# Ordering of the row-statistics buffer on the Vector engine in the two LayerNorm stages (first_moments and residual)

A Trainium2 kernel in raw Bass, reviewed for correctness before it was run.

## The reference

~~~python
import numpy as np
import jax
import jax.numpy as jnp
def _softmax(x, axis=-1):
    return jax.nn.softmax(x, axis=axis)
def _gelu(x):
    return jax.nn.gelu(x, approximate=True)
def _silu(x):
    return jax.nn.silu(x)
def _sigmoid(x):
    return jax.nn.sigmoid(x)
def _layernorm(x, axis=-1, eps=1e-05):
    m = jnp.mean(x, axis=axis, keepdims=True)
    v = jnp.var(x, axis=axis, keepdims=True)
    return (x - m) / jnp.sqrt(v + eps)
def _scatter_add(tgt, idx, src, axis=0):
    return tgt.at[idx].add(src)
def _segment_sum(src, seg, n):
    return jax.ops.segment_sum(src, seg, n)
kernel_name = 'mk_flamingo_gated_d1_seqx_r4_a3a7af'
def setup_inputs(seed: int=0):
    np.random.seed(seed)
    _w = jnp.asarray
    def _rec_inputs():
        import jax
        import jax.numpy as jnp
        _rk = jax.random.key(seed)
        x = 2.818e-05 + 1 * jax.random.normal(jax.random.fold_in(_rk, 1), (16, 256, 256), jnp.float32)
        _lenS = 256 - jax.random.randint(jax.random.fold_in(_rk, 7), (16,), 0, max(1, 256 // 4) + 1, jnp.int32)
        _lenS2 = 256 - jax.random.randint(jax.random.fold_in(_rk, 8), (16,), 0, max(1, 256 // 4) + 1, jnp.int32)
        _ctx_1024P = jax.random.normal(jax.random.fold_in(_rk, 11), (16, 16, 256), jnp.float32)
        _ctx_1024c = jax.random.dirichlet(jax.random.fold_in(_rk, 511), 0.3 * jnp.ones((16,), jnp.float32), (16, 256))
        _ctx_1024t = jnp.einsum('bsk,bkd->bsd', _ctx_1024c, _ctx_1024P)
        _ctx_1024t = _ctx_1024t * jax.lax.rsqrt(jnp.mean(jnp.square(_ctx_1024t)) + 1e-12) * 0.953939
        ctx_1024 = 7.22013e-05 + 1.00017 * (_ctx_1024t + 0.3 * jax.random.normal(jax.random.fold_in(_rk, 611), (16, 256, 256), jnp.float32))
        _g = jax.random.normal(jax.random.fold_in(_rk, 9001), (2, 1), jnp.float32)
        _g = jnp.sign(_g) * jnp.maximum(jnp.abs(_g), 1.0) + (_g == 0) * 1.0
        g_xattn = _g[0]
        g_ffn = _g[1]
        return (x, ctx_1024, g_xattn, g_ffn)
    x, ctx_1024, g_xattn, g_ffn = _rec_inputs()
    def _L0_xattn_setup():
        import jax, jax.numpy as jnp
        import numpy as np
        INPUT_SIZE = 256
        HIDDEN_SIZE = 256
        key = jax.random.key(seed)
        kq, kc, k1, k2, k3 = jax.random.split(key, 5)
        B, LQ, LC = (8, 256, 512)
        q = jax.random.normal(kq, (B, LQ, INPUT_SIZE), dtype=jnp.float32)
        c = jax.random.normal(kc, (B, LC, INPUT_SIZE), dtype=jnp.float32)
        s = 1.0 / np.sqrt(INPUT_SIZE)
        wq = jax.random.normal(k1, (INPUT_SIZE, HIDDEN_SIZE), dtype=jnp.float32) * s
        wk = jax.random.normal(k2, (INPUT_SIZE, HIDDEN_SIZE), dtype=jnp.float32) * s
        wv = jax.random.normal(k3, (INPUT_SIZE, HIDDEN_SIZE), dtype=jnp.float32) * s
        return {'q': q, 'c': c, 'wq': wq, 'wk': wk, 'wv': wv}
    _L0_xattn_all = _L0_xattn_setup()
    _L0_xattn_in = {k: v for k, v in _L0_xattn_all.items() if k in ('wq', 'wk', 'wv')}
    del _L0_xattn_all
    def _L0_ffn_setup():
        import jax, jax.numpy as jnp
        import numpy as np
        TOP_K = 2
        key = jax.random.key(seed)
        ks = jax.random.split(key, 5)
        B, S, D, H, E = (2, 512, 256, 704, 8)
        x = jax.random.normal(ks[0], (B, S, D), dtype=jnp.float32)
        Wg = jax.random.normal(ks[1], (E, D), dtype=jnp.float32) * 0.02
        W1 = jax.random.normal(ks[2], (E, H, D), dtype=jnp.float32) * 0.02
        W2 = jax.random.normal(ks[3], (E, H, D), dtype=jnp.float32) * 0.02
        W3 = jax.random.normal(ks[4], (E, D, H), dtype=jnp.float32) * 0.02
        return {'x': x, 'Wg': Wg, 'W1': W1, 'W2': W2, 'W3': W3}
    _L0_ffn_all = _L0_ffn_setup()
    _L0_ffn_in = {k: v for k, v in _L0_ffn_all.items() if k in ('Wg', 'W1', 'W2', 'W3')}
    del _L0_ffn_all
    return {'x': x, 'ctx_1024': ctx_1024, 'g_xattn': g_xattn, 'g_ffn': g_ffn, 'L0_xattn_wq': _L0_xattn_in['wq'], 'L0_xattn_wk': _L0_xattn_in['wk'], 'L0_xattn_wv': _L0_xattn_in['wv'], 'L0_ffn_Wg': _L0_ffn_in['Wg'], 'L0_ffn_W1': _L0_ffn_in['W1'], 'L0_ffn_W2': _L0_ffn_in['W2'], 'L0_ffn_W3': _L0_ffn_in['W3']}
def reference(x, ctx_1024, g_xattn, g_ffn, L0_xattn_wq, L0_xattn_wk, L0_xattn_wv, L0_ffn_Wg, L0_ffn_W1, L0_ffn_W2, L0_ffn_W3):
    import jax
    import jax.numpy as jnp
    def _L0_xattn_ref(q, c, wq, wk, wv):
        import jax, jax.numpy as jnp
        import numpy as np
        INPUT_SIZE = 256
        HIDDEN_SIZE = 256
        Q = jnp.einsum('bld,dh->blh', c, wq)
        K = jnp.einsum('bld,dh->blh', q, wk)
        V = jnp.einsum('bld,dh->blh', q, wv)
        attn = jnp.einsum('bch,bqh->bcq', Q, K)
        attn = jax.nn.softmax(attn, axis=2)
        out = jnp.einsum('bcq,bqh->bch', attn, V)
        return out
    def _L0_ffn_ref(x, Wg, W1, W2, W3):
        import jax, jax.numpy as jnp
        import numpy as np
        TOP_K = 2
        B, S, D = x.shape
        E = Wg.shape[0]
        xt = x.reshape(B * S, D)
        scores = xt @ Wg.T
        topk_scores, topk_idx = jax.lax.top_k(scores, TOP_K)
        gate = jax.nn.silu(jnp.einsum('td,ehd->teh', xt, W1))
        up = jnp.einsum('td,ehd->teh', xt, W2)
        y = jnp.einsum('teh,edh->ted', gate * up, W3)
        onehot = jax.nn.one_hot(topk_idx, E, dtype=x.dtype)
        w = jnp.einsum('tke,tk->te', onehot, topk_scores)
        out = jnp.einsum('te,ted->td', w, y)
        return out.reshape(B, S, D)
    x = x + jnp.tanh(g_xattn[0]) * _L0_xattn_ref(ctx_1024, _layernorm(x, axis=-1), L0_xattn_wq, L0_xattn_wk, L0_xattn_wv)
    x = x + jnp.tanh(g_ffn[0]) * _L0_ffn_ref(_layernorm(x, axis=-1), L0_ffn_Wg, L0_ffn_W1, L0_ffn_W2, L0_ffn_W3)
    return x
_drawn_inputs = setup_inputs
def setup_inputs(seed=0):
    import zlib
    import numpy as np
    out = dict(_drawn_inputs(seed))
    spreads = {}
    factors = {'L0_ffn_Wg': 5.229, 'L0_ffn_W1': 4.704, 'L0_ffn_W2': 4.632, 'L0_ffn_W3': 4.647}
    for name, (base, spread) in spreads.items():
        noise = np.random.default_rng([zlib.crc32(name.encode()), seed]).standard_normal(out[name].shape)
        drawn = base * np.exp(spread * noise) if base else spread * noise
        out[name] = jnp.asarray(drawn.astype(out[name].dtype))
    for name, factor in factors.items():
        out[name] = (out[name] * factor).astype(out[name].dtype)
    return out
~~~

## The kernel before

This version failed with a data race:

~~~text
RaceCondition: Single-core race (core 0)
WRITE(stats) without proper synchronization with prior op READ(stats) which is DVE instruction #7, but this WRITE is only synchronized with DVE instructions through #6.
Prior Instruction I-6806 : DVE BNStatsAggregate wait:S[s_st1]>=1 out=[dt.float32@mv1_set:[[8, 128], [1, 2]]] in=[dt.float32@stats_set:[[24, 128], [1, 6]]] 
Current Instruction I-6809 : DVE BNStats wait:S[s_x_1]>=16 out=[dt.float32@stats_set:[[24, 128], [1, 6]]] in=[dt.float32@xa_set+512:[[4096, 128], [1, 256]]] 
~~~

Parts that the change does not touch are left out, as marked.

~~~python
from contextlib import ExitStack
import numpy as np
import concourse.bass as bass
from concourse import mybir
ALU = mybir.AluOpType
ACT = mybir.ActivationFunctionType
F32 = mybir.dt.float32
BF16 = mybir.dt.bfloat16
F16 = mybir.dt.float16
I32 = mybir.dt.int32
U32 = mybir.dt.uint32
AX_X = mybir.AxisListType.X
P = 128
EPS = 1e-5
TOP_K = 2
ONE = 1 << 23
XN_EXP = 11
def gated_cross_attention_and_experts(nc, x, ctxT, g_xattn, g_ffn, wqT, wkT, wv, WgT, W1T, W2T, W3T, out):
    B, S, D = x.shape
    E = WgT.shape[1]
    H = W3T.shape[0]
    T = B * S
    KD = D // P
    KT = S // P
    NT = T // P
    KF = H // P
    HL = H - KF * P
    KH = KF + 1
    KM = 2 * KF + 1
    HM = KF * P
    HB = H // 2
    HEAD = 31
    ROW = D + 16
    W_AT, ID_AT = D, D + E
    RING = 8
    REGION = T + P
    MOE_TILES = (TOP_K * T + E * (P - 1)) // P
    BANK = 512
    ARENA = 6656
    COUNTED = B - 6
    ROWS = 4
    EARLY = 16
    LATE = MOE_TILES - EARLY
    PEELED = 12
# ... lines 45 to 48 left out
    PARTS = [(0, 0), (1, 0), (0, 1)]
    CONSTS = 2
    UNROLL = 8
# ... lines 52 to 58 left out
    xs = nc.dram_tensor("rows_by_expert", (E * REGION, ROW), F32, kind="Internal").ap()
    with ExitStack() as ctx:
        def sb(name, shape, dt=F32):
            return ctx.enter_context(nc.sbuf_tensor(name, shape, dt))
        def sem(name):
            return ctx.enter_context(nc.semaphore(name))
        psum = ctx.enter_context(nc.psum_tensor("psum", [P, 8, BANK], F32))
        bank = [psum[:, i, :] for i in range(8)]
        arena = ctx.enter_context(nc.sbuf_tensor("arena", [P, ARENA], F32))
# ... lines 68 to 203 left out
        s_st2 = sem("s_st2")
        s_mv1 = sem("s_mv1")
        s_mv2 = sem("s_mv2")
        s_ve = sem("s_ve")
        s_rstd = sem("s_rstd")
# ... lines 209 to 273 left out
        y_ps = [bank[4 + k][:, 0:D] for k in range(2)]
        def at_least(eng, s, v):
            if not (isinstance(v, int) and v <= 0):
                eng.wait_ge(s, v)
# ... lines 278 to 313 left out
        def _(sp):
# ... lines 315 to 318 left out
            def load_ctx(m):
                at_least(sp, s_v, m - 1)
                sp.dma_start(ctx_s[:, m % 2], ctx_v[m]).then_inc(s_ctx[m % 2], 16)
            def load_w12(m):
                at_least(sp, s_lo12, m - 1)
                sp.dma_start(w12_in[:, m % 2], (W1_v, W2_v)[m % 2][:, :, m // 2, :]).then_inc(s_w12[m % 2], 16)
            def load_w3(e):
                at_least(sp, s_lo3, e)
                sp.dma_start(w3_in[:, 0:KF, :], W3_v[:, :, e, :]).then_inc(s_w3, 16)
                for half in range(2):
# ... lines 329 to 390 left out
        def _(pool):
# ... lines 392 to 415 left out
            def deviations(n):
                k = n % 2
                a, b = (0 if live(n - 2) else KT), (2 * KT if live(n + 1) else KT)
                if live(n - 2):
                    pool.wait_ge(s_mv2, n - 1)
                if live(n + 1):
                    pool.wait_ge(s_mv1, n + 2)
                at_least(pool, s_exp, n)
                if live(n - 2):
                    ins = pool.tensor_scalar(var_eps[:, k, 0:KT], mv2[:, k, :, 1], EPS, 2.0 ** (-2 * XN_EXP), ALU.add, ALU.mult)
# ... lines 426 to 476 left out
        def _(act):
# ... lines 478 to 492 left out
            def norm_rows(m):
                act.wait_ge(s_shift, m + 1)
                at_least(act, s_xn2, m)
                for t in range(KT):
                    ins = act.activation(xn2f[:, t, :], xa[:, x_at(m) + t, :], ACT.Identity,
# ... lines 498 to 502 left out
            def store_rows(m):
                act.wait_ge(s_x2, m + 1)
                at_least(act, s_x2st[m % 2], 16 * (m // 2))
                act.dma_start(out_v[m], xa[:, x_at(m):x_at(m) + KT, :]).then_inc(s_x2st[m % 2], 16)
            def exponents(m):
# ... lines 508 to 513 left out
            def squares(u):
                e = u // 2
                act.wait_ge(s_w12[u % 2], 16 * e + 16)
                at_least(act, s_ssq, u)
                ins = act.activation((w1, w2)[u % 2][0][:, :, e * H:(e + 1) * H].bitcast(BF16), w12_in[:, u % 2], ACT.Square,
                                     accum_out=ssq[:, 0:1])
# ... lines 520 to 556 left out
            def gate(i, u):
                act.wait_ge(s_g, i + 1)
                at_least(act, s_hmul, i)
                act.activation(act_g, g_ps, ACT.Silu, scale=w_unscale[:, 0, bass.ds(expert[u], 1)].bitcast(F32)).then_inc(s_silu, 1)
            def high(i, j, k):
# ... lines 562 to 592 left out
        def _(pe):
            pe.wait_ge(s_wk, 16)
            pe.wait_ge(s_centred, 3)
            for i in range(KD):
                for h in range(KD):
                    ins = pe.matmul(z_ps[:, i, :], wk_t[:, h, i * P:(i + 1) * P], wq_t[:, h, :],
                                    start=(h == 0), stop=(h == KD - 1))
            ins.then_inc(s_qk, 1)
            pe.wait_ge(s_const, CONSTS)
            def turn(dst, src, rows, cols, ident=ident):
                for c in range(cols):
                    for t in range(rows):
                        ins = pe.transpose(dst[:, c, t * P:(t + 1) * P], src[:, t, c * P:(c + 1) * P], ident[:])
                return ins
            def product(dst, left, right):
                for t in range(2):
                    for c in range(2):
                        ins = pe.matmul(dst[:, t, :], left[:, c, t * P:(t + 1) * P], right[:, c, :],
                                        start=(c == 0), stop=(c == 1))
                return ins
            def turn_probs(m):
                pe.wait_ge(s_exp, m + 1)
                at_least(pe, s_pt_copied, m)
                turn(pt_ps, probs, KT, KT).then_inc(s_pt, 1)
            def rank(m):
                pe.wait_ge(s_rcopy, m + 1)
                pe.wait_ge(s_seen1, m + 1)
                pe.matmul(rank_ps, before[:], mask[:].rearrange("p t e -> p (t e)"), start=True, stop=False)
                pe.matmul(rank_ps, ones[:], seen[:, m % 2].rearrange("p t e -> p (t e)"),
                          start=False, stop=True).then_inc(s_rank, 1)
            def values(m):
                pe.wait_ge(s_pt_copied, m + 1)
                pe.wait_ge(s_v_copied, m + 1)
                at_least(pe, s_x2, m)
                product(o_ps, probs_t, v_s[:, m % 2]).then_inc(s_pv, 1)
            def turn_rows(m):
                pe.wait_ge(s_xn2, m + 1)
                at_least(pe, s_t2_copied, m)
                for h in range(2):
                    ins = turn(t2_ps[:, h], xn2r[:, m % ROWS, :, h * D // 2:(h + 1) * D // 2].bitcast(F16), KT, KD, ident16)
                ins.then_inc(s_t2, 1)
            def router(m):
                pe.wait_ge(s_t2_copied, m + 1)
                at_least(pe, s_rcopy, m)
                at_least(pe, s_place, m - 1)
                pe.wait_ge(s_wg, 2)
                for t in range(KT):
                    for q, (a, b) in enumerate(PARTS):
                        for c in range(KD):
                            ins = pe.matmul(rt_ps[:, t * E:(t + 1) * E], xn2_t[:, a, c, t * P:(t + 1) * P], wg[b][:, c, :],
                                            start=(q == 0 and c == 0), stop=(q == 2 and c == KD - 1))
                ins.then_inc(s_rt, 1)
            def count(m):
                pe.wait_ge(s_seen, m)
                pe.matmul(cnt_ps, ones[:], seen[:, m % 2, 0, :], start=True, stop=True).then_inc(s_cnt, 1)
            def weight_sum(u):
                pe.wait_ge(s_sq, u + 1)
                at_least(pe, s_half, u)
                w = 1 + u % 2
                pe.matmul(ssq_ps[:, 0:w], ones_f[:], ssq[:, 0:w], start=True, stop=True).then_inc(s_ssq, 1)
            for n in range(-1, B):
                k = n % 2
                if live(n):
                    if n == 0:
                        pe.wait_ge(s_qk_copied, 1)
                    pe.wait_ge(s_ctx[k], 16 * (n // 2) + 16)
                    at_least(pe, s_z_copied, n)
                    product(z_ps, qk, ctx_s[:, k]).then_inc(s_z, 1)
                    at_least(pe, s_v_copied, n)
                    if n == 0:
                        pe.wait_ge(s_w, 32)
                    product(v_ps, ctx_s[:, k], wv_s).then_inc(s_v, 1)
                if n == 0:
                    pe.wait_ge(s_rt_sq, 1)
                    pe.matmul(rt_ssq_ps, ones_f[:], rt_ssq[:], start=True, stop=True).then_inc(s_rt_ssq, 1)
                if live(n - 3):
                    turn_rows(n - 3)
                if live(n - 1):
                    turn_probs(n - 1)
                if live(n):
                    pe.wait_ge(s_z_copied, n + 1)
                    pe.wait_ge(s_t1_copied, n + 1)
                    product(sc_ps, x_t, z_s).then_inc(s_sc, 1)
                if live(n - 3):
                    router(n - 3)
                if n == COUNTED + 4:
                    count(COUNTED)
                if live(n - 4):
                    rank(n - 4)
                if live(n):
                    weight_sum(n)
                if live(n - 1):
                    values(n - 1)
                if live(n + 1):
                    m = n + 1
                    pe.wait_ge(s_x[m % RING], 16 * (m // RING) + 16)
                    at_least(pe, s_t1_copied, m)
                    turn(t1_ps, xa[:, x_at(m):x_at(m) + KT, :], KT, KD).then_inc(s_t1, 1)
            pe.wait_ge(s_lo12, 2 * E)
            pe.wait_ge(s_map, 1)
            def to_hidden(ps, w, e, k):
                for b in range(2):
                    for q, (x_part, w_part) in enumerate(PARTS):
                        for c in range(KD):
                            ins = pe.matmul(ps[:, b, :], xg_t[:, k, x_part, c, :], w[w_part][:, c, bass.ds(e * H + b * HB, HB)],
                                            start=(q == 0 and c == 0), stop=(q == 2 and c == KD - 1))
                return ins
            held = [pe.alloc_register(f"expert_{u}") for u in range(UNROLL)]
            earlier = [pe.alloc_register(f"expert_before_{u}") for u in range(2)]
            expert = {}
            for u in range(2):
                pe.reg_mov(held[UNROLL - 2 + u], 0)
            def take(i, n):
                for u in range(2):
                    pe.reg_mov(earlier[u], held[UNROLL - 2 + u])
                    expert[u - 2] = pe.snap(earlier[u], min_val=0, max_val=E - 1)
                take_experts(pe, held, expert, i, n)
            def moe_step(i, j, k4, u, on):
                k = k4 % 2
                at = i if isinstance(i, int) else None
                if on(i):
                    pe.wait_ge(s_xgt[k], 16 * j + 16)
                    at_least(pe, s_silu, i)
                    if at == 0:
                        pe.wait_ge(s_t1_copied, B)
                    to_hidden(g_ps, w1, expert[u], k).then_inc(s_g, 1)
                    if at == 0:
                        turn_probs(B - 1)
                        turn_rows(B - 3)
                        pe.wait_ge(s_v_copied, B)
                    if at == 2 or at == 3:
                        router(B - 4 + i)
                        rank(B - 5 + i)
                    if at == 4:
                        rank(B - 1)
                        count(B)
                    at_least(pe, s_hmul, i)
                    to_hidden(u_ps, w2, expert[u], k).then_inc(s_u, 1)
                    if at == 0:
                        router(B - 3)
                        rank(B - 4)
                        values(B - 1)
                    if at == 1:
                        turn_rows(B - 2)
                if on(i - 2):
                    if at == 2:
                        pe.wait_ge(s_lo3, E)
                    pe.wait_ge(s_ht[k], 16 * j)
                    at_least(pe, s_y_copied, i - 3)
                    if at == 3:
                        pe.wait_ge(s_x2, B)
                    parts = [(c, 0, c) for c in range(KH)] + [(c, 1, c) for c in range(KH)] + [(KH + c, 0, c) for c in range(KF)]
                    for q, (c, w_part, r) in enumerate(parts):
                        ins = pe.matmul(y_ps[k], hid_t[k][:, c, :], w3[w_part][:, r, bass.ds(expert[u - 2] * D, D)],
                                        start=(q == 0), stop=(q == len(parts) - 1))
                    ins.then_inc(s_y, 1)
                    if at == 2:
                        turn_rows(B - 1)
            over_moe_tiles(pe, moe_step, take, lambda: pe.wait_ge(s_map, 2))
        @block.vector
        def _(dve):
            dve.wait_ge(s_const, CONSTS)
            def scales(half_exp, ssq_at, scale_at, s_h, s_s, n):
                dve.tensor_scalar(half_exp, ssq_at.bitcast(I32), 24, None, ALU.logical_shift_right).then_inc(s_h, 1)
                dve.wait_ge(s_h, n + 1)
                dve.tensor_scalar(scale_at, half_exp, -float(ONE), 203.0 * ONE, ALU.mult, ALU.add).then_inc(s_s, 1)
            def unscale(dst, half_exp, less):
                return dve.tensor_scalar(dst, half_exp, float(ONE), float((51 - less) * ONE), ALU.mult, ALU.add)
            def router_weights(n):
                if isinstance(n, int) and n == 0:
                    dve.wait_ge(s_rt_ssq, 1)
                    scales(rt_half[:], rt_ssq_ps, rt_scale[:], s_rt_half, s_rt_scale, 0)
                    unscale(rt_unscale[:], rt_half[:], XN_EXP)
                if isinstance(n, int) and n == 1:
                    dve.wait_ge(s_rt_scale, 1)
                    dve.wait_ge(s_wg, 1)
                    dve.scalar_tensor_tensor(out=wg[1][:], in0=wg_s[:], scalar=rt_scale[:].bitcast(F32), in1=wg[0][:],
                                             op0=ALU.mult, op1=ALU.subtract).then_inc(s_wg, 1)
            def lo12(u):
                e, k = u // 2, u % 2
                w = (w1, w2)[k]
                dve.wait_ge(s_hi12, u + 1)
                for c in range(KD):
                    ins = dve.scalar_tensor_tensor(out=w[1][:, c, e * H:(e + 1) * H], in0=w12_in[:, k, c],
                                                   scalar=w_scale[:, 0:1].bitcast(F32), in1=w[0][:, c, e * H:(e + 1) * H],
                                                   op0=ALU.mult, op1=ALU.subtract)
                ins.then_inc(s_lo12, 1)
            def lo3(e):
                dve.wait_ge(s_hi3, e + 1)
                dve.scalar_tensor_tensor(out=w3[1][:, :, e * D:(e + 1) * D], in0=w3_in[:], scalar=w_scale[:, 1:2].bitcast(F32),
                                         in1=w3[0][:, :, e * D:(e + 1) * D], op0=ALU.mult, op1=ALU.subtract).then_inc(s_lo3, 1)
            def centre():
                dve.wait_ge(s_wq, 16)
                dve.tensor_reduce(wq_mean[:], wq_t, AX_X, ALU.add).then_inc(s_centred, 1)
                dve.wait_ge(s_centred, 1)
                dve.tensor_scalar(wq_mean[:], wq_mean[:], 1.0 / D, None, ALU.mult).then_inc(s_centred, 1)
                dve.wait_ge(s_centred, 2)
                for c in range(KD):
                    ins = dve.tensor_scalar(wq_t[:, c, :], wq_t[:, c, :], wq_mean[:, c:c + 1], None, ALU.subtract)
                ins.then_inc(s_centred, 1)
            def first_moments(m):
                k = m % 2
                dve.wait_ge(s_x[m % RING], 16 * (m // RING) + 16)
                for t in range(KT):
                    ins = dve.bn_stats(stats[:, 0, t, :], xa[:, x_at(m) + t, :])
                ins.then_inc(s_st1, 1)
                dve.wait_ge(s_st1, m + 1)
                at_least(dve, s_rstd, m - 1)
                for t in range(KT):
                    ins = dve.bn_aggr(mv1[:, k, t, :], stats[:, 0, t, :])
                ins.then_inc(s_mv1, 1)
            def high_rows(m):
                k = m % 2
                dve.wait_ge(s_rstd, m + 4)
                dve.scalar_tensor_tensor(out=shift[:, k, :], in0=mv2[:, k, :, 0], scalar=-1.0, in1=rstd[:, k, 0:KT],
                                         op0=ALU.mult, op1=ALU.mult).then_inc(s_shift, 1)
                if m >= ROWS:
                    dve.wait_ge(s_scat[k], 16 * KT * TOP_K * (m // 2 - 1))
                for t in range(KT):
                    ins = dve.tensor_scalar(xn2r[:, m % ROWS, t, 0:D // 2].bitcast(F16), xa[:, x_at(m) + t, :], mv2[:, k, t, 0:1],
                                            rstd[:, k, t:t + 1], ALU.subtract, ALU.mult)
                ins.then_inc(s_xh, 1)
            def slots(m):
                k = m % 2
                dve.wait_ge(s_rank, m + 1)
                dve.tensor_tensor(place[:], rank_ps.rearrange("p (t e) -> p t e", t=KT),
                                  region_of[:].unsqueeze(1).to_broadcast([P, KT, E]), ALU.add).then_inc(s_place, 1)
                dve.wait_ge(s_place, m + 1)
                for c in range(TOP_K):
                    ins = dve.tensor_tensor(placed[:, :, c, :], hot[:, :, c, :], place[:], ALU.mult)
                ins.then_inc(s_placed, 1)
                dve.wait_ge(s_placed, m + 1)
                at_least(dve, s_scat[k], 16 * KT * TOP_K * (m // 2))
                with nc.allow_low_precision(reason="whole numbers below 2 ** 24"):
                    dve.tensor_reduce(slot_i[:, k, :], placed[:].rearrange("p t c e -> p (t c) e"), AX_X,
                                      ALU.add).then_inc(s_slot, 1)
            def maxima(m):
                dve.wait_ge(s_sc, m + 1)
                dve.tensor_reduce(nmax[:], sc_ps, AX_X, ALU.max, negate=True).then_inc(s_raw, 1)
                dve.wait_ge(s_raw, m + 1)
                dve.wait_ge(s_rstd, m + 1)
                dve.tensor_tensor(nbias[:, m % 2, :], nmax[:], rstd[:, 1 - m % 2, KT:2 * KT], ALU.mult).then_inc(s_max, 1)
            def residual(m):
                dve.wait_ge(s_exp, m + 1)
                dve.reciprocal(rsum[:], sums[:, m % 2, :]).then_inc(s_rsum, 1)
                dve.wait_ge(s_rsum, m + 1)
                dve.wait_ge(s_pv, m + 1)
                for t in range(KT):
                    x2 = xa[:, x_at(m) + t, :]
                    ins = dve.scalar_tensor_tensor(out=x2, in0=o_ps[:, t, :], scalar=rsum[:, t:t + 1], in1=x2,
                                                   op0=ALU.mult, op1=ALU.add)
                ins.then_inc(s_x2, 1)
                dve.wait_ge(s_x2, m + 1)
                for t in range(KT):
                    ins = dve.bn_stats(stats[:, 1, t, :], xa[:, x_at(m) + t, :])
                ins.then_inc(s_st2, 1)
                dve.wait_ge(s_st2, m + 1)
                for t in range(KT):
                    ins = dve.bn_aggr(mv2[:, m % 2, t, :], stats[:, 1, t, :])
                ins.then_inc(s_mv2, 1)
            def choose(m):
                k = m % 2
                dve.wait_ge(s_rt, m + 1)
                for t in range(KT):
                    ins = dve.max(top8[:, t, :], rt_ps[:, t * E:(t + 1) * E])
                ins.then_inc(s_top, 1)
                dve.tensor_copy(xn2r[:, m % ROWS, :, ID_AT].bitcast(I32), token[:, KT * m:KT * m + KT])
                dve.wait_ge(s_top, m + 1)
                for t in range(KT):
                    ins = dve.max_index(idx8[:, t, :], top8[:, t, :], rt_ps[:, t * E:(t + 1) * E])
                ins.then_inc(s_idx, 1)
                dve.wait_ge(s_idx, m + 1)
                dve.tensor_tensor(hot[:], idx8[:, :, 0:TOP_K].unsqueeze(3).to_broadcast([P, KT, TOP_K, E]),
                                  iota_e[:].unsqueeze(1).unsqueeze(1).to_broadcast([P, KT, TOP_K, E]),
                                  ALU.is_equal).then_inc(s_hot, 1)
                dve.wait_ge(s_hot, m + 1)
                at_least(dve, s_rank, m)
                dve.tensor_tensor(mask[:], hot[:, :, 0, :], hot[:, :, 1, :], ALU.add).then_inc(s_mask, 1)
                dve.wait_ge(s_mask, m + 1)
                at_least(dve, s_seen, m)
                dve.tensor_tensor(seen[:, k, 1, :], seen[:, k, 0, :], mask[:, 0, :], ALU.add).then_inc(s_seen1, 1)
                dve.scalar_tensor_tensor(out=xn2r[:, m % ROWS, :, W_AT:W_AT + E], in0=rt_ps.rearrange("p (t e) -> p t e", t=KT),
                                         scalar=rt_unscale[:].bitcast(F32), in1=mask[:], op0=ALU.mult, op1=ALU.mult).then_inc(s_rcopy, 1)
                dve.wait_ge(s_seen1, m + 1)
                dve.tensor_tensor(seen[:, 1 - k, 0, :], seen[:, k, 1, :], mask[:, 1, :], ALU.add).then_inc(s_seen, 1)
            def units():
                dve.wait_ge(s_half, B)
                dve.wait_ge(s_tanh, 1)
                unscale(w_unscale[:, 0:2, :], halves[:, 0:2, :], XN_EXP)
                unscale(w_unscale[:, 2, :], halves[:, 2, :], 0)
                dve.tensor_scalar(h_unit[:, 0, :], halves[:, 0, :], -float(ONE), float((203 - HEAD) * ONE), ALU.mult, ALU.add)
                link(dve.tensor_scalar(h_unit[:, 1, :], halves[:, 0, :], float(ONE), float((51 + HEAD) * ONE), ALU.mult, ALU.add))
                link(dve.tensor_tensor(unscale_y[:], w_unscale[:, 1, :].bitcast(F32), w_unscale[:, 2, :].bitcast(F32), ALU.mult))
                dve.scalar_tensor_tensor(out=unscale_y[:], in0=unscale_y[:], scalar=tanh_g[:, 1:2], in1=h_unit[:, 1, :].bitcast(F32),
                                         op0=ALU.mult, op1=ALU.mult).then_inc(s_unit, 1)
            plan = [0]
            def link(ins):
                plan[0] += 1
                ins.then_inc(s_plan, 1)
                dve.wait_ge(s_plan, plan[0])
            def ends(tiles):
                link(dve.tensor_tensor(ntile_upto[:], upto[0:1], tiles[:].unsqueeze(1).to_broadcast([1, E, E]), ALU.mult))
                link(dve.tensor_reduce(tile_end[:], ntile_upto[:], AX_X, ALU.add))
            def past(late):
                n = (EARLY, LATE)[late]
                link(dve.tensor_tensor(is_past[late], tile_end[:].unsqueeze(1).to_broadcast([1, n, E]),
                                       iota_i[0:1, 0:n].unsqueeze(2).to_broadcast([1, n, E]), ALU.is_le))
                dve.tensor_tensor(past_n[late], is_past[late], spare[:].unsqueeze(1).to_broadcast([1, n, E]), ALU.mult)
                link(dve.tensor_reduce(tile_e[late], is_past[late], AX_X, ALU.add))
            def full_tiles():
                plan[0] += 1
                dve.wait_ge(s_plan, plan[0])
                link(dve.tensor_scalar(ntile[:], cnt_i[:], P.bit_length() - 1, None, ALU.logical_shift_right))
                dve.tensor_scalar(spare[:], ntile[:], -1.0, float(REGION // P), ALU.mult, ALU.add)
                ends(ntile)
                past(0)
                dve.tensor_copy(e_i[:, 0:EARLY], tile_e[0])
                link(dve.tensor_reduce(tile_row[0], past_n[0], AX_X, ALU.add))
                link(dve.tensor_tensor(tile_row[0], tile_row[0], iota_i[0:1, 0:EARLY], ALU.add))
                dve.tensor_scalar(row_i[:, 0:EARLY], tile_row[0], float(P), None, ALU.mult).then_inc(s_map, 1)
                link(dve.tensor_tensor(first[:], tile_end[:], ntile[:], ALU.subtract))
                dve.tensor_scalar(first[:], first[:], float(EARLY), None, ALU.min)
                link(dve.tensor_scalar(tile_end[:], tile_end[:], float(EARLY), None, ALU.min))
                link(dve.tensor_tensor(done[:, 0:E], tile_end[:], first[:], ALU.subtract))
                link(dve.tensor_tensor(first[:], done[:, 1:E + 1], done[:, 0:E], ALU.subtract))
            def pads():
                dve.tensor_tensor(pad_f[:], cnt_ps[0:1], region_of[0:1, :], ALU.add)
                link(dve.tensor_scalar(cnt_i[:], cnt_ps[0:1], float(P - 1), None, ALU.add))
                dve.tensor_copy(pad_i[:], pad_f[:]).then_inc(s_pad_at, 1)
                link(dve.tensor_scalar(ntile[:], cnt_i[:], P.bit_length() - 1, None, ALU.logical_shift_right))
                link(dve.tensor_tensor(left[:], ntile[:], done[:, 0:E], ALU.subtract))
                dve.tensor_scalar(spare[:], left[:], -1.0, float(REGION // P), ALU.mult, ALU.add)
                ends(left)
                link(dve.tensor_tensor(spare[:], spare[:], first[:], ALU.add))
            def other_tiles():
                past(1)
                dve.tensor_scalar(tile_e[1], tile_e[1], float(E - 1), None, ALU.min)
                link(dve.tensor_reduce(tile_row[1], past_n[1], AX_X, ALU.add))
                dve.tensor_copy(e_i[:, EARLY:MOE_TILES], tile_e[1])
                link(dve.scalar_tensor_tensor(out=tile_row[1], in0=tile_row[1], scalar=done[:, 0:1], in1=iota_i[0:1, 0:LATE],
                                              op0=ALU.add, op1=ALU.add))
                dve.tensor_scalar(row_i[:, EARLY:MOE_TILES], tile_row[1], float(P), pad_f[:, E - 1:E], ALU.mult, ALU.min).then_inc(s_map, 1)
            centre()
            for n in range(-2, B):
                k, e = n % 2, n // 2
                router_weights(n)
                if live(n - 4):
                    choose(n - 4)
                if live(n + 2):
                    first_moments(n + 2)
                if live(n - 2):
                    high_rows(n - 2)
                if live(n):
                    dve.wait_ge(s_ssq, n + 1)
                if n == COUNTED + 4:
                    dve.wait_ge(s_cnt, 1)
                    dve.tensor_scalar(cnt_i[:], cnt_ps[0:1], 0.0, None, ALU.add).then_inc(s_plan, 1)
                if live(n - 4):
                    slots(n - 4)
                if live(n):
                    half_exp = halves[:, k:1 + 2 * k, e]
                    scales(half_exp, ssq_ps[:, 0:1 + k], w_scale[:, 0:1 + k], s_half, s_scale, n)
                    maxima(n)
                if n == COUNTED + 4:
                    full_tiles()
                if n == B - 1:
                    lo12(n)
                if live(n - 1):
                    residual(n - 1)
                if live(n) and n < B - 1:
                    lo12(n)
                    if k == 1:
                        lo3(e)
            units()
            lo3(E - 1)
            choose(B - 4)
            held = [dve.alloc_register(f"expert_{u}") for u in range(UNROLL)]
            expert = {}
            def combined(i, j, k, k4, e):
                dve.wait_ge(s_silu, i + 1)
                dve.wait_ge(s_u, i + 1)
                at_least(dve, s_hi, i)
                at_least(dve, s_lo, i)
                dve.scalar_tensor_tensor(out=hid, in0=u_ps, scalar=h_unit[:, 0, bass.ds(e, 1)].bitcast(F32), in1=act_g,
                                         op0=ALU.mult, op1=ALU.mult).then_inc(s_hmul, 1)
                dve.wait_ge(s_row[k], 16 * j + 16)
                at_least(dve, s_y_copied, i - 3)
                dve.tensor_tensor(wsum[:, k4:k4 + 1], meta[:, k, bass.ds(e, 1)], unscale_y[:, bass.ds(e, 1)], ALU.mult).then_inc(s_wsum, 1)
                if not (isinstance(i, int) and i < 4):
                    dve.wait_ge(s_add[k], 16 * (j - 1))
                dve.tensor_copy(id_s[:, k4:k4 + 1], meta[:, k, E:E + 1].bitcast(I32)).then_inc(s_id, 1)
            def low(i, k):
                dve.wait_ge(s_hi, i + 1)
                flat = hid.rearrange("p b h -> p (b h)")
                dve.tensor_tensor(hid_p[k][:, H:H + HL], flat[:, HM:H], hid_p[k][:, HM:H], ALU.subtract)
                dve.tensor_tensor(hid_p[k][:, H + HL:2 * H], flat[:, 0:HM], hid_p[k][:, 0:HM], ALU.subtract).then_inc(s_lo, 1)
            def moe_step(i, j, k4, u, on):
                k = k4 % 2
                at = i if isinstance(i, int) else None
                if at == 1 or at == 2:
                    choose(B - 4 + i)
                if at == 3:
                    slots(B - 2)
                    choose(B - 1)
                if at == 4:
                    dve.wait_ge(s_cnt, 2)
                    slots(B - 1)
                if on(i):
                    combined(i, j, k, k4, expert[u])
                    if at == 0:
                        high_rows(B - 2)
                        slots(B - 4)
                        residual(B - 1)
                    if at == 1:
                        high_rows(B - 1)
                    low(i, k)
                    if at == 1:
                        slots(B - 3)
                if at == 5:
                    pads()
                if at == 6:
                    other_tiles()
            dve.wait_ge(s_unit, 1)
            dve.wait_ge(s_map, 1)
            over_moe_tiles(dve, moe_step, lambda i, n: take_experts(dve, held, expert, i, n), lambda: dve.wait_ge(s_map, 2))
def kernel(x, ctx_1024, g_xattn, g_ffn, L0_xattn_wq, L0_xattn_wk, L0_xattn_wv, L0_ffn_Wg, L0_ffn_W1, L0_ffn_W2, L0_ffn_W3):
    import concourse.bacc as bacc
    from concourse.bass_utils import run_bass_kernel_spmd
    e, h, d = L0_ffn_W1.shape
    laid = {
        "x": x,
        "ctxT": np.transpose(ctx_1024, (0, 2, 1)),
        "g_xattn": g_xattn,
        "g_ffn": g_ffn,
        "wqT": np.transpose(L0_xattn_wq),
        "wkT": np.transpose(L0_xattn_wk),
        "wv": L0_xattn_wv,
        "WgT": np.transpose(L0_ffn_Wg),
        "W1T": np.transpose(L0_ffn_W1, (2, 0, 1)).reshape(d, e * h),
        "W2T": np.transpose(L0_ffn_W2, (2, 0, 1)).reshape(d, e * h),
        "W3T": np.transpose(L0_ffn_W3, (2, 0, 1)),
    }
    nc = bacc.Bacc("TRN2", target_bir_lowering=False, num_devices=1, dynamic_dma_scratch_size=8192)
    arrays, args = {}, []
    for name, a in laid.items():
        a = np.ascontiguousarray(a)
        arrays[f"in_{name}"] = a
        args.append(nc.dram_tensor(f"in_{name}", a.shape, mybir.dt.from_np(a.dtype), kind="ExternalInput").ap())
    args.append(nc.dram_tensor("out_0", (x.shape[0] * x.shape[1] + P, x.shape[2]), F32, kind="ExternalOutput").ap())
    gated_cross_attention_and_experts(nc, *args)
    r = run_bass_kernel_spmd(nc, [arrays], core_ids=[0])
    return r.results[0]["out_0"][:x.shape[0] * x.shape[1]].reshape(x.shape)
~~~

## The change

The scratch tile `stats` holds the `bn_stats` output of each row block until `bn_aggr` folds it into a mean and variance, and it is reused on every block. The change makes the Vector engine wait until the previous block's aggregation has completed before it overwrites the tile. `s_mv1` guards the half used by the first normalisation, and `s_mv2` guards the half used by the second.

~~~diff
--- before.py
+++ after.py
@@ -792,8 +792,9 @@
                 ins.then_inc(s_centred, 1)
             def first_moments(m):
                 k = m % 2
                 dve.wait_ge(s_x[m % RING], 16 * (m // RING) + 16)
+                at_least(dve, s_mv1, m)
                 for t in range(KT):
                     ins = dve.bn_stats(stats[:, 0, t, :], xa[:, x_at(m) + t, :])
                 ins.then_inc(s_st1, 1)
                 dve.wait_ge(s_st1, m + 1)
@@ -842,8 +843,9 @@
                     ins = dve.scalar_tensor_tensor(out=x2, in0=o_ps[:, t, :], scalar=rsum[:, t:t + 1], in1=x2,
                                                    op0=ALU.mult, op1=ALU.add)
                 ins.then_inc(s_x2, 1)
                 dve.wait_ge(s_x2, m + 1)
+                at_least(dve, s_mv2, m)
                 for t in range(KT):
                     ins = dve.bn_stats(stats[:, 1, t, :], xa[:, x_at(m) + t, :])
                 ins.then_inc(s_st2, 1)
                 dve.wait_ge(s_st2, m + 1)
~~~

## The check

The check is the build for the chip, then a run in the instruction-level simulator with its race detector on. The run must end, and the outputs must be finite and agree with the reference within bounds. The ways it can end:

A. it passes
B. a data race: two accesses to the same memory (SBUF, PSUM or DRAM) that nothing orders, a PSUM bank conflict among them
C. a semaphore race: a wait that different increments can meet, or an increment or clear that is not ordered with a wait and can change what the wait sees
D. deadlock or hang: instructions wait on each other for ever, whether the build finds the cycle, the simulator stops, or the run times out
E. NaN or inf turns up in an output or on the way
F. wrong values: finite, but they differ from the reference by more than the check allows
G. a read of memory that was never written or still holds another tile's data, or an access out of bounds
H. the build refuses the kernel: no space, an operand or instruction that the hardware rules do not allow, or a check of the builder such as low-precision accumulation
I. the chip stops the program with an error

## The review, before the run

**The reported race.** The Vector stream begins with four instructions in `centre()`. Next come two `bn_stats` (#5, #6) and two `bn_aggr` (#7, #8) for m=0, and then `bn_stats` for m=1 as #9. The last self-wait before #9 was `dve.wait_ge(s_st1, m + 1)`, which covers only through #6. Both aggregations that read `stats[:, 0]` were therefore open.

`at_least(dve, s_mv1, m)` with m=1 waits for `s_mv1 >= 1`. The second `bn_aggr` of m=0 raises that count, so #7 and #8 are both covered. For m=0 the helper skips the wait. At m=2 it waits for 2, which block 1 has supplied.

**Counts and deadlock.** In the code shown, `s_mv1` rises once per `first_moments` and `s_mv2` once per `residual`, both on the Vector engine. Each new wait asks for m, which an earlier Vector instruction has already been issued to supply. Neither wait can block for ever or be met by another increment. Pool's waits, `s_mv1 >= n + 2` and `s_mv2 >= n - 1`, keep their meaning.

**`stats[:, 1]`.** `dve.wait_ge(s_x2, m + 1)` already follows the previous block's `bn_aggr` in Vector order. The second new wait is redundant and harmless.

**`mv1`, `mv2`, `rstd`.**
- `deviations(n)` appears to bring `s_rstd` to n+2.
- Overwriting `mv1[k]` for block m needs `deviations(m-3)`, count m-1, which is exactly the wait.
- Overwriting `mv2` in `residual(m)` needs count m+2. `high_rows(m-1)`, earlier in the same trip, waits for m+3.
- In the tail, `high_rows(B-2)` precedes `residual(B-1)` and waits for B+2.

**Other reuse on the Vector engine.** The detector also wants same-engine write-after-read ordered, so each scratch tile matters.
- `top8`, `idx8`, `hot`, `mask`: the `s_top`, `s_idx` and `s_hot` waits in `choose` cover all earlier Vector work.
- `place`, `placed`: `s_place` and `s_placed` order them within `slots`. The last reduce is covered by the next trip's self-waits, and in the tail by `choose` or `residual` waits.
- `nmax`, `nbias`, `rsum`, `w_scale`: `s_raw`, `s_rsum`, `s_x2` and `s_half` cover the Vector side. `s_exp` and `s_hi12`/`s_hi3` cover ScalarE.
- `seen`: `at_least(dve, s_rank, m)` closes TensorE's reads. `count(10)` is closed by `s_cnt` at n=14, before `choose(11)` rewrites that half.
- Planning code: each dependent step goes through `link`. `spare` and `past_n` are covered by the next link before they are read.

**Scatter semaphores.** `high_rows(m)` waits for 64·(m//2−1) on its parity before scatter m−2 can be issued. `slots(m)` waits for 64·(m//2) before scatter m. Partial increments cannot satisfy either wait early.

**PSUM small results, if router, rank, count and weight sums share a bank.** `router(m)` waits for `s_rcopy` m and `s_place` m−1. `turn_probs(n)` transitively follows the read of `ssq_ps`. `dve.wait_ge(s_ssq, n + 1)` precedes `slots`, so `weight_sum` has finished. The Trainium skill's PSUM page says two engines in one bank and quadrant collide even at different columns, so this ordering matters.

**Tail progress.** At MoE step 0, TensorE's `router(B-3)` needs `choose(B-4)`, which runs before the loop. `residual(B-1)` needs `values(B-1)`, which is issued after `rank(B-4)`. No cycle is visible.

**Values.** The edit adds only waits. Arithmetic, shapes and dtypes are untouched.

**Least trusted.** The earlier run stopped at Vector instruction 9, so that run gives no evidence for nearly everything after it. The weakest visible spot is n=0. The Vector engine reads `rt_ssq_ps` while TensorE may go on to `weight_sum(0)`. Nothing shown orders the two if they share a bank, and the bank layout is in omitted lines. Arena aliasing between the attention and expert phases is also hidden. No visible line turns these into a definite fault.

Chances: A 60%, B 19%, C 3%, D 5%, E 2%, F 7%, G 2%, H 1%, I 1%.

Forecast: A.

## The result

The version deadlocked.

~~~text
DeadlockException: Deadlock detected!
simulate(): machine quiescent with 15 timeline(s) still parked — deadlock:
  core 0 I-1270: parked on SemWait { wait: SyncWait { sync_type: semaphore, id: 158, ant_name: Some("s_exp"), wait_mode: sem_ge_imm, wait_value: Some(17), wait_reg: None }, receive_overhead_ns: 35 }
  core 0 I-1272: parked on DeviceAcquire { device: Engine { engine: Pool, component: WAIT_STAGE }, role: OTHER, parts: DeviceParts { mask: 65535, mode: 0 } }
  core 0 I-1275: parked on DeviceAcquire { device: Engine { engine: Pool, component: WAIT_STAGE }, role: OTHER, parts: DeviceParts { mask: 65535, mode: 0 } }
  core 0 I-1878: parked on SemWait { wait: SyncWait { sync_type: semaphore, id: 130, ant_name: Some("s_shift"), wait_mode: sem_ge_imm, wait_value: Some(16), wait_reg: None }, receive_overhead_ns: 4 }
  core 0 I-269: parked on SemWait { wait: SyncWait { sync_type: semaphore, id: 195, ant_name: Some("s_lo"), wait_mode: sem_ge_imm, wait_value: Some(2), wait_reg: None }, receive_overhead_ns: 0 }
  core 0 I-3670: parked on SemWait { wait: SyncWait { sync_type: semaphore, id: 148, ant_name: Some("s_xn2"), wait_mode: sem_ge_imm, wait_value: Some(16), wait_reg: None }, receive_overhead_ns: 12 }
  core 0 I-7870: parked on SemWait { wait: SyncWait { sync_type: semaphore, id: 147, ant_name: Some("s_rstd"), wait_mode: sem_ge_imm, wait_value: Some(19), wait_reg: None }, receive_overhead_ns: 7 }
  core 0 I-7872: parked on DeviceAcquire { device: Engine { engine: DVE, component: WAIT_STAGE }, role: OTHER, parts: DeviceParts { mask: 65535, mode: 0 } }
  core 0 I-7873: parked on DeviceAcquire { device: Engine { engine: DVE, component: WAIT_STAGE }, role: OTHER, parts: DeviceParts { mask: 65535, mode: 0 } }
  core 0 I-7875: parked on DeviceAcquire { device: Engine { engine: DVE, component: WAIT_STAGE }, role: OTHER, parts: DeviceParts { mask: 65535, mode: 0 } }
  core 0 I-7876: parked on DeviceAcquire { device: Engine { engine: DVE, component: WAIT_STAGE }, role: OTHER, parts: DeviceParts { mask: 65535, mode: 0 } }
  core 0 I-7878: parked on DeviceAcquire { device: Engine { engine: DVE, component: WAIT_STAGE }, role: OTHER, parts: DeviceParts { mask: 65535, mode: 0 } }
  core 0 I-7880: parked on DeviceAcquire { device: Engine { engine: DVE, component: WAIT_STAGE }, role: OTHER, parts: DeviceParts { mask: 65535, mode: 0 } }
  core 0 I-7881: parked on DeviceAcquire { device: Engine { engine: DVE, component: WAIT_STAGE }, role: OTHER, parts: DeviceParts { mask: 65535, mode: 0 } }
[cut]
~~~

## The repair

A later version passed the same check. Against the failing version:

~~~diff
--- before.py
+++ after.py
@@ -414,19 +414,19 @@
             pool.iota(iota_i[:], [[1, MOE_TILES]], base=0, channel_multiplier=0,
                       allow_small_or_imprecise_dtypes=True).then_inc(s_const, CONSTS)
             def deviations(n):
                 k = n % 2
                 a, b = (0 if live(n - 2) else KT), (2 * KT if live(n + 1) else KT)
                 if live(n - 2):
                     pool.wait_ge(s_mv2, n - 1)
                 if live(n + 1):
                     pool.wait_ge(s_mv1, n + 2)
-                at_least(pool, s_exp, n)
+                at_least(pool, s_exp, min(n, B))
                 if live(n - 2):
                     ins = pool.tensor_scalar(var_eps[:, k, 0:KT], mv2[:, k, :, 1], EPS, 2.0 ** (-2 * XN_EXP), ALU.add, ALU.mult)
                 if live(n + 1):
                     ins = pool.tensor_scalar(var_eps[:, k, KT:2 * KT], mv1[:, 1 - k, :, 1], EPS, None, ALU.add)
                 ins.then_inc(s_ve, 1)
                 pool.wait_ge(s_ve, n + 2)
                 pool.tensor_tensor(rstd[:, k, a:b], var_eps[:, k, a:b], neg_half[:, a:b], ALU.pow).then_inc(s_rstd, 1)
             def scatter(m):
                 k = m % 2
~~~

## Why

**The fault.** The Pool line `at_least(pool, s_exp, n)` in `deviations(n)` asks for one more increment than `s_exp` ever receives. The line already stands in the kernel before the change. The earlier run stopped at the `stats` race on an early Vector instruction, so it gave no evidence about the tail. The added `s_mv1` and `s_mv2` waits removed that stop and let execution reach the old fault.

**The arithmetic.** `x` has shape (16, 256, 256), so B = 16. In the printed code, blocks 0 to 15 wait on `s_exp` for m + 1: `pe.wait_ge(s_exp, m + 1)` in `turn_probs` and `dve.wait_ge(s_exp, m + 1)` in `residual`. This fits one increment per block and a final count of 16.

`deviations` runs past the last block, because it also prepares the second normalisation two trips later through `live(n - 2)`. Its `pool.wait_ge(s_ve, n + 2)` counts one call per trip from n = -1, so after call n `s_rstd` stands at n + 2.

The last block's second normalisation is `high_rows(15)`, which executes `dve.wait_ge(s_rstd, m + 4)`, that is 19. Only `deviations(17)` can supply that. Before it does so, that call waits for `s_exp` >= 17. Its waits on `s_mv2` and `s_mv1` are guarded by `live(...)`; this one was not bounded.

**Order and holders.**
- Pool: in `deviations(17)` the `s_exp` wait comes before the `s_rstd` increment. The tool prints a wait parked on `s_exp` for 17, which matches this line.
- Vector engine: `high_rows(B - 1)` stands at MoE step 1, after `combined` and before `low(i, k)`. Its first line waits for `s_rstd` >= 19 and parks. Its `s_shift` increment and the second `s_lo` increment come later in that stream.
- ScalarE: `act.wait_ge(s_shift, m + 1)` in `norm_rows(15)` asks for 16, which `high_rows(15)` would supply.
- The wait on `s_xn2` for 16 matches `turn_rows(15)` on TensorE, which stands behind `norm_rows(15)`.
- The wait on `s_lo` for 2 needs `low(1, k)`. The code of its waiter is not printed.

This is not a cycle. One wait cannot be met, and the other printed semaphore waits stand downstream of it. The lines parked on `WAIT_STAGE` are Pool and Vector instructions parked at those engines' own wait stage.

**The repair.** `min(n, B)` is the only difference between the failing version and the passing one, so that line decides. For n up to 16 the value is unchanged. For n = 17 it asks for 16, which is reachable.

By reading, no ordering is lost. A wait for B already covers every `s_exp` increment there is. At n = 17 the call writes only columns 0 to KT - 1, since `live(18)` is false and b is KT. So this is a cure, not a silencing. The `s_mv1` and `s_mv2` waits have nothing to do with the deadlock; no printed line is parked on either, and the passing version keeps them.

**Not settled.** The ScalarE line that increments `s_exp`, the Pool calls of `deviations`, and the waiter on `s_lo` are left out. The tool output is cut after fourteen of fifteen parked entries. No run of a version with the `min` but without the two added waits is shown.

## On a chip

The fault would also do harm on a chip: Pool would wait for a semaphore value that no instruction supplies, and the Vector engine, ScalarE and TensorE would stall behind it until the execute times out. This rests on the code's counts and on the Trainium skill's page on debugging hangs, which lists unsatisfiable semaphore waits as a cause of kernel hangs; it was not run there.

## The review in hindsight

The review's paragraph on counts and deadlock covered only `s_mv1` and `s_mv2`. It then took a supplier on trust: "`deviations(n)` appears to bring `s_rstd` to n+2." That formula is right, but the waits inside `deviations` were never tested at its last call.

The review worked out that "`high_rows(B-2)` precedes `residual(B-1)` and waits for B+2" and stopped one block short. `high_rows(B-1)` waits for B+3 = 19, which needs `deviations(17)`. The printed line `at_least(pool, s_exp, n)` then asks for 17, while the other printed waits on `s_exp` never ask for more than 16. That value of 19, with the `live(n - 2)` guard just above, showed that this helper runs beyond the last block.

"Tail progress" followed only `router(B-3)` and `residual(B-1)` and concluded "No cycle is visible." A wait that nobody can satisfy needs no cycle.

The remark that the earlier run "gives no evidence for nearly everything after it" was right and pointed towards a check of the old waits at the end of the loops. The review instead named n = 0 as the weakest visible spot.

## What to carry to other kernels

When a change fixes a fault that stopped the run early, treat all the code behind that point as untested, including lines the change leaves alone. For every semaphore, compare the largest value any wait asks for with the total that its increments add up to. Do this above all in software-pipelined helpers whose trip index runs past the last block. A helper with some waits guarded by a range test and one left unbounded deserves its last trip worked out in numbers.
